# A change to a kernel

A Trainium2 kernel in Tile for eight cores. Each change is traced through the code before it is run; then its result is given, and at the end why.

## The inputs

From the reference program:

~~~python
kernel_name = 'mk_cond_resid_d2_seqx_r2_4a87ed'
_drawn_inputs = setup_float32
def setup_float32(seed: int=0):
    np.random.seed(seed)
    _w = jnp.asarray
    def _rec_inputs():
        import jax
        import jax.numpy as jnp
        _rk = jax.random.key(0)
        x = -0.000125 + 0.9999 * jax.random.normal(jax.random.fold_in(_rk, 1), (4, 1024, 512), jnp.float32)
        _lenS = 1024 - jax.random.randint(jax.random.fold_in(_rk, 7), (4,), 0, max(1, 1024 // 4) + 1, jnp.int32)
        _lenS2 = 1024 - jax.random.randint(jax.random.fold_in(_rk, 8), (4,), 0, max(1, 1024 // 4) + 1, jnp.int32)
        cond_1024 = 0.00513981 + 1.0024 * jax.random.normal(jax.random.fold_in(_rk, 11), (4, 512), jnp.float32)
        return (x, cond_1024)
    x, cond_1024 = _rec_inputs()
    def _L0_cond_setup():
        import jax, jax.numpy as jnp
        import numpy as np
        IN_FEATURES = 512
        OUT_FEATURES = 512
        BATCH = 32
        SEQ = 512
        EPS = 1e-08
        key = jax.random.key(0)
        k1, k2, k3 = jax.random.split(key, 3)
        Efou = jax.random.normal(k1, (BATCH, SEQ, IN_FEATURES), dtype=jnp.float32)
        y = jax.random.normal(k2, (BATCH, IN_FEATURES), dtype=jnp.float32)
        weight = jax.random.normal(k3, (IN_FEATURES, OUT_FEATURES), dtype=jnp.float32)
        return {'Efou': Efou, 'y': y, 'weight': weight}
    _L0_cond_all = _L0_cond_setup()
    _L0_cond_in = {k: v for k, v in _L0_cond_all.items() if k in ('weight',)}
    del _L0_cond_all
    def _L1_cond_setup():
        import jax, jax.numpy as jnp
        import numpy as np
        D, HS, HE, E, K = (512, 1024, 512, 8, 2)
        B, T = (4, 512)
        N_SHARED = 1
        key = jax.random.key(0)
        ks = jax.random.split(key, 9)
        g = lambda k, shape, s: jax.random.normal(k, shape, jnp.float32) * s
        return {'x': g(ks[0], (B, T, D), 1.0), 't_emb': g(ks[1], (B, D), 1.0), 'router_W': g(ks[2], (2 * D, E), 0.01), 'router_bias': jnp.zeros((E,), jnp.float32), 'w1': g(ks[3], (D, HS), 0.02), 'w3': g(ks[4], (D, HS), 0.02), 'w2': g(ks[5], (HS, D), 0.02), 'W1e': g(ks[6], (E, D, HE), 0.02), 'W2e': g(ks[7], (E, HE, D), 0.02)}
    _L1_cond_all = _L1_cond_setup()
    _L1_cond_in = {k: v for k, v in _L1_cond_all.items() if k in ('router_W', 'router_bias', 'w1', 'w3', 'w2', 'W1e', 'W2e')}
    del _L1_cond_all
    return {'x': x, 'cond_1024': cond_1024, 'L0_cond_weight': _L0_cond_in['weight'], 'L1_cond_router_W': _L1_cond_in['router_W'], 'L1_cond_router_bias': _L1_cond_in['router_bias'], 'L1_cond_w1': _L1_cond_in['w1'], 'L1_cond_w3': _L1_cond_in['w3'], 'L1_cond_w2': _L1_cond_in['w2'], 'L1_cond_W1e': _L1_cond_in['W1e'], 'L1_cond_W2e': _L1_cond_in['W2e']}
def setup_float32(seed=0):
    import zlib
    import numpy as np
    out = dict(_drawn_inputs(seed))
    spreads = {'L1_cond_router_bias': (0.0, 0.769)}
    factors = {'L1_cond_router_W': 19.985}
    for name, (base, spread) in spreads.items():
        noise = np.random.default_rng([zlib.crc32(name.encode()), seed]).standard_normal(out[name].shape)
        drawn = base * np.exp(spread * noise) if base else spread * noise
        out[name] = jnp.asarray(drawn.astype(out[name].dtype))
    for name, factor in factors.items():
        out[name] = (out[name] * factor).astype(out[name].dtype)
    return out
def setup_inputs():
    return {k: jnp.asarray(v).astype(jnp.bfloat16) for k, v in setup_float32(0).items()}
~~~

## The kernel

This version passes the check below.

~~~python
from contextlib import ExitStack
from concourse import bass, mybir
from concourse.libnrt import PhysicalAddress, get_dma_mask_from_physical, logical_to_physical_core_id
BF = mybir.dt.bfloat16
F32 = mybir.dt.float32
U32 = mybir.dt.uint32
I32 = mybir.dt.int32
ALU = mybir.AluOpType
ACTF = mybir.ActivationFunctionType
AX = mybir.AxisListType
T = 512
NT = 4
K = 4
MAXT = 15
BASET = 10
LATE = 7
NP = 8
def input_shard_spec():
    return {
        "x": (("core_a", "core_b"), "hbm", None),
        "cond_1024": (("core_a", "core_b"), None),
    }
def kernel(tc, ins, outs):
    nc = tc.nc
    V = nc.vector
    x, cond = ins["x"], ins["cond_1024"]
    out = outs[0]
    W0d, W1d, W2d = ins["L0_cond_weight"], ins["L1_cond_W1e"], ins["L1_cond_W2e"]
    xd = nc.dram_tensor("x2_rows", [T, 512], BF)
    yd = nc.dram_tensor("y_rows", [2 * T, 512], BF)
    with ExitStack() as es:
        C = es.enter_context(tc.sbuf_pool(name="const", bufs=1))
        W = es.enter_context(tc.sbuf_pool(name="work", bufs=2))
        S4 = es.enter_context(tc.sbuf_pool(name="silu", bufs=6))
        WR = es.enter_context(tc.sbuf_pool(name="w1ring", bufs=4))
        R = es.enter_context(tc.sbuf_pool(name="routed", bufs=3))
        PS = es.enter_context(tc.psum_pool(name="ps", bufs=2))
        PT = es.enter_context(tc.psum_pool(name="pt", bufs=2))
        PH = es.enter_context(tc.psum_pool(name="ph", bufs=2))
        PY = es.enter_context(tc.psum_pool(name="py", bufs=2))
        early = ExitStack()
        E = early.enter_context(tc.sbuf_pool(name="early", bufs=1))
        xT = E.tile([128, K, T], BF, name="xT")
        w0 = E.tile([128, K, 512], BF, name="w0")
        c4 = C.tile([4, 128], BF, name="c4")
        def load_w0(eng, j):
            eng.dma_start(out=w0[:, 2 * j:2 * j + 2, :],
                          in_=W0d[256 * j:256 * j + 256, :].rearrange("(k p) c -> p k c", p=128))
        nc.sync.dma_start(out=c4[:], in_=cond[0, :].rearrange("(k p) -> k p", p=128))
        for j in range(2):
            load_w0(nc.sync, j)
            nc.sync.dma_start_transpose(out=xT[:, 2 * j:2 * j + 2, :], in_=x[0, :, 256 * j:256 * j + 256])
        rw = C.tile([128, 8, 8], BF, name="rw")
        nc.sync.dma_start(out=rw[:], in_=ins["L1_cond_router_W"].rearrange("(k p) e -> p k e", p=128))
        rb = C.tile([128, 8], BF, name="rb")
        nc.sync.dma_start(out=rb[:], in_=ins["L1_cond_router_bias"][:].unsqueeze(0).to_broadcast([128, 8]))
        w1 = C.tile([128, K, 1024], BF, name="w1")
        w3 = C.tile([128, K, 1024], BF, name="w3")
        for j in range(2):
            c = slice(512 * j, 512 * j + 512)
            nc.sync.dma_start(out=w1[:, :, c], in_=ins["L1_cond_w1"][:, c].rearrange("(k p) c -> p k c", p=128))
            nc.sync.dma_start(out=w3[:, :, c], in_=ins["L1_cond_w3"][:, c].rearrange("(k p) c -> p k c", p=128))
        w2 = C.tile([128, 8, 512], BF, name="w2")
        ET = mybir.EngineType
        pid = nc.sync.partition_id()
        order = ExitStack()
        order.enter_context(tc.manual_schedule(engines={ET.PE, ET.DVE, ET.Activation, ET.Pool, ET.SP}))
        wz = C.tile([128, 512], BF, name="wz")
        V.memset(wz[:], 0.0)
        ones1 = C.tile([128, 1], BF, name="ones1")
        V.memset(ones1[:], 1.0)
        onesM = C.tile([128, 128], BF, name="onesM")
        V.memset(onesM[:], 1.0)
        mhalf = C.tile([128, K], F32, name="mhalf")
        V.memset(mhalf[:], -0.5)
        ident = C.tile([128, 128], BF, name="ident")
        nc.gpsimd.affine_select(out=ident[:], in_=onesM[:], pattern=[[1, 128]], compare_op=ALU.is_equal,
                                fill=0.0, base=0, channel_multiplier=-1)
        wu = PY.tile([128, 512], F32, name="py")
        cps = PT.tile([128, K], BF, name="pt")
        for w in range(18):
            nc.tensor.matmul(wu[:, 0:256], wz[:, 0:128], wz[:, 0:256], start=True, stop=True)
            if w == 13:
                nc.tensor.transpose(cps[:, :], c4[:, :], ident[:4, :4])
        dummy = C.tile([128, 1], F32, name="dummy")
        nc.scalar.activation(dummy[:], wz[:, 0:1], ACTF.Sigmoid)
        cT = C.tile([128, K], F32, name="cT")
        V.tensor_copy(cT[:], cps[:, :])
        ys = C.tile([128, K], F32, name="ys")
        V.tensor_scalar(out=ys[:], in0=cT[:], scalar1=float(512.0 ** -0.5), scalar2=None, op0=ALU.mult)
        we = E.tile([128, K, 512], BF, name="we")
        sq = E.tile([128, K, 512], BF, name="sq")
        def make_we(k):
            V.tensor_scalar(out=we[:, k, :], in0=w0[:, k, :], scalar1=ys[:, k:k + 1], scalar2=None, op0=ALU.mult)
        for k in range(K):
            make_we(k)
            if k % 2 == 0:
                nc.scalar.activation(sq[:, k, :], w0[:, k, :], ACTF.Square, scale=ys[:, k:k + 1])
            else:
                V.tensor_tensor(out=sq[:, k, :], in0=we[:, k, :], in1=we[:, k, :], op=ALU.mult)
        cB = C.tile([128, K, 128], BF, name="cB")
        for k in range(K):
            nc.scalar.copy(cB[:, k, :], cT[:, k:k + 1].to_broadcast([128, 128]))
        ps4 = [P.tile([128, T], F32, name=n) for P, n in ((PT, "pt"), (PT, "pt"), (PH, "ph"), (PH, "ph"))]
        vps = PY.tile([128, K], F32, name="py")
        def norms(ks):
            for j in ks:
                for o in range(K):
                    nc.tensor.matmul(vps[:, o:o + 1], sq[:, j, o * 128:(o + 1) * 128], ones1[:, :], start=j == 0 and o == 0,
                                     stop=j == K - 1 and o == K - 1)
        for half_k in range(2):
            for o in range(K):
                for k in range(2 * half_k, 2 * half_k + 2):
                    nc.tensor.matmul(ps4[o][:, :], we[:, k, o * 128:(o + 1) * 128], xT[:, k, :], start=k == 0, stop=k == K - 1)
                if (half_k, o) == (0, 2):
                    norms(range(K))
        ve = C.tile([128, K], F32, name="ve")
        V.tensor_scalar(out=ve[:], in0=vps[:, :], scalar1=1e-8, scalar2=None, op0=ALU.add)
        d = C.tile([128, K], F32, name="d")
        nc.gpsimd.tensor_tensor(out=d[:], in0=ve[:], in1=mhalf[:], op=ALU.pow)
        def iota(name, shape, pattern, base=0, cm=0, dt=F32):
            t = C.tile(shape, dt, name=name)
            nc.gpsimd.iota(t[:], pattern=pattern, base=base, channel_multiplier=cm,
                           allow_small_or_imprecise_dtypes=True)
            return t
        iota8 = iota("iota8", [128, 8], [[1, 8]])
        iotaS = iota("iotaS", [128, 128], [[1, 128]], base=1, dt=BF)
        tneg = iota("tneg", [128, MAXT], [[-128, MAXT]], base=1)
        iotaT = iota("iotaT", [1, MAXT], [[1, MAXT]])
        iota512 = iota("iota512", [128, T], [[1, T]])
        thr = iota("thr", [128, 8, 4], [[0, 8], [128, 4]])
        MV = C.tile([128, NT, MAXT, 6], BF, name="MV")
        for j, step, base, cm in ((0, 0, 0, 1), (1, 128, 0, 0), (2, 0, 0, 0), (3, 0, 0, 1), (4, 128, -2048, 0)):
            nc.gpsimd.iota(MV[:, :, :, j:j + 1], pattern=[[step, NT], [0, MAXT], [0, 1]], base=base,
                           channel_multiplier=cm, allow_small_or_imprecise_dtypes=True)
        off = iota("off", [128, 2], [[2048, 2]])
        tri = C.tile([128, 128], BF, name="tri")
        nc.gpsimd.affine_select(out=tri[:], in_=onesM[:], pattern=[[1, 128]], compare_op=ALU.is_gt,
                                fill=0.0, base=0, channel_multiplier=-1)
        ut = C.tile([128, 8, 8], F32, name="ut")
        nc.gpsimd.memset(ut[:], 1.0)
        nc.gpsimd.affine_select(out=ut[:], in_=ut[:], pattern=[[1, 8], [-1, 8]], compare_op=ALU.is_ge,
                                fill=0.0, base=0, channel_multiplier=0)
        x2T = C.tile([128, K, T], BF, name="x2T")
        g = C.tile([128, 8, T], BF, name="g")
        sh = {}
        def shared_mm(h, w, pool, name, ks=range(K)):
            if (h, w) not in sh:
                sh[h, w] = pool.tile([128, T], F32, name=name)
            wt = w1 if w == 0 else w3
            for k in ks:
                nc.tensor.matmul(sh[h, w][:, :], wt[:, k, h * 128:(h + 1) * 128], x2T[:, k, :], start=k == 0, stop=k == K - 1)
        def shared_sig(h):
            sg = S4.tile([128, T], BF, name="sg")
            h1 = S4.tile([128, T], BF, name="h1")
            h3 = S4.tile([128, T], BF, name="h3")
            nc.scalar.activation(sg[:], sh[h, 0][:, :], ACTF.Sigmoid)
            nc.scalar.copy(h1[:], sh[h, 0][:, :])
            nc.scalar.copy(h3[:], sh[h, 1][:, :])
            def product():
                V.tensor_tensor(out=h1[:], in0=h1[:], in1=sg[:], op=ALU.mult)
                V.tensor_tensor(out=g[:, h, :], in0=h1[:], in1=h3[:], op=ALU.mult)
            return product
        def half(n):
            h, w = divmod(n, 2)
            shared_mm(h, w, PS, "ps")
            if w == 0:
                th = W.tile([128, T], F32, name="th")
                sl = W.tile([128, T], BF, name="slt")
                nc.scalar.activation(th[:], sh[h, 0][:, :], ACTF.Tanh, scale=0.5)
                V.scalar_tensor_tensor(out=sl[:], in0=th[:], scalar=1.0, in1=sh[h, 0][:, :], op0=ALU.add, op1=ALU.mult)
                sh[h, 2] = sl
            else:
                V.scalar_tensor_tensor(out=g[:, h, :], in0=sh[h, 1][:, :], scalar=0.5, in1=sh[h, 2][:], op0=ALU.mult, op1=ALU.mult)
        x2n = C.tile([128, NT, 512], BF, name="x2n")
        lp = PY.tile([128, NT, 8], F32, name="py")
        for i in range(NT):
            for k in range(K):
                nc.tensor.matmul(lp[:, i, :], cB[:, k, :], rw[:, 4 + k, :], start=i == 0 and k == 0, stop=False)
        tpn = {}
        def trans(i, ks=range(K)):
            if i not in tpn:
                tpn[i] = PT.tile([128, 512], BF, name="pt")
            for k in ks:
                nc.tensor.transpose(tpn[i][:, k * 128:(k + 1) * 128], x2T[:, k, i * 128:(i + 1) * 128], ident[:])
        mod = {}
        for o in range(1, K, 2):
            mod[o] = W.tile([128, T], BF, name="mod")
            nc.scalar.mul(mod[o][:], ps4[o][:, :], d[:, o:o + 1])
        for o in range(K):
            if o % 2 == 0:
                V.scalar_tensor_tensor(out=x2T[:, o, :], in0=ps4[o][:, :], scalar=d[:, o:o + 1], in1=xT[:, o, :],
                                       op0=ALU.mult, op1=ALU.add)
            else:
                V.tensor_tensor(out=x2T[:, o, :], in0=mod[o][:], in1=xT[:, o, :], op=ALU.add)
            for i in range(NT):
                nc.tensor.matmul(lp[:, i, :], x2T[:, o, i * 128:(i + 1) * 128], rw[:, o, :], start=False, stop=o == K - 1 and i == NT - 1)
            shared_mm(0, 0, PS, "ps", [o])
            shared_mm(1, 0, PS, "ps", [o])
        s = C.tile([128, NT, 8], F32, name="s")
        nc.scalar.activation(s[:], lp[:, :, :], ACTF.Sigmoid)
        trans(0)
        nc.scalar.copy(x2n[:, 0, :], tpn[0][:, :])
        trans(1)
        nc.scalar.copy(x2n[:, 1, :], tpn[1][:, :])
        shared_mm(0, 1, PH, "ph")
        mul = {0: shared_sig(0)}
        sel = C.tile([128, NT, 8], F32, name="sel")
        V.tensor_tensor(out=sel[:], in0=s[:], in1=rb[:].unsqueeze(1).to_broadcast([128, NT, 8]), op=ALU.add)
        m8 = C.tile([128, NT, 8], F32, name="m8")
        ix = C.tile([128, NT, 8], U32, name="ix")
        for i in range(NT):
            V.max(m8[:, i, :], sel[:, i, :])
        for i in range(NT):
            V.max_index(ix[:, i, :], m8[:, i, :], sel[:, i, :])
        OH = C.tile([128, 2, NT, 8], F32, name="OH")
        V.tensor_tensor(out=OH[:], in0=iota8[:].unsqueeze(1).unsqueeze(1).to_broadcast([128, 2, NT, 8]),
                        in1=ix[:, :, 0:2].rearrange("p i k -> p k i").unsqueeze(3).to_broadcast([128, 2, NT, 8]), op=ALU.is_equal)
        M = C.tile([128, NT, 8], BF, name="M")
        V.tensor_tensor(out=M[:], in0=OH[:, 0], in1=OH[:, 1], op=ALU.add)
        ct = PY.tile([128, 8], F32, name="py")
        rk = PY.tile([128, NT, 8], F32, name="py")
        for i in range(NT):
            nc.tensor.matmul(ct[:, :], onesM[:], M[:, i, :], start=i == 0, stop=i == NT - 1)
        for i in range(NT):
            nc.tensor.matmul(rk[:, i, :], tri[:], M[:, i, :], start=True, stop=i == 0)
            for j in range(i):
                nc.tensor.matmul(rk[:, i, :], onesM[:], M[:, j, :], start=False, stop=j == i - 1)
        trans(2)
        nc.scalar.copy(x2n[:, 2, :], tpn[2][:, :])
        trans(3)
        nc.scalar.copy(x2n[:, 3, :], tpn[3][:, :])
        tiles = BASET - LATE
        for k in range(2):
            nc.sync.dma_start(out=yd[k * T:k * T + 128 * tiles, :].rearrange("(i p) c -> p i c", p=128),
                              in_=wz[:].unsqueeze(1).to_broadcast([128, tiles, 512]))
        def load_shared_w2(j):
            c = slice(256 * j, 256 * j + 256)
            nc.sync.dma_start(out=w2[:, :, c], in_=ins["L1_cond_w2"][:, c].rearrange("(k p) c -> p k c", p=128))
        for j in range(2):
            if j == 1:
                load_shared_w2(0)
            nc.sync.dma_start(out=xd[j * 256:j * 256 + 256, :].rearrange("(i p) c -> p i c", p=128),
                              in_=x2n[:, 2 * j:2 * j + 2, :])
        shared_mm(1, 1, PH, "ph")
        mul[1] = shared_sig(1)
        nv = C.tile([128, 2, 8], F32, name="nv")
        gt = C.tile([128, 8, 4], F32, name="gt")
        V.tensor_tensor(out=gt[:], in0=ct[:, :].unsqueeze(2).to_broadcast([128, 8, 4]), in1=thr[:], op=ALU.is_gt)
        V.tensor_scalar(out=nv[:, 1, :], in0=ct[:, :], scalar1=0.0, scalar2=None, op0=ALU.is_gt)
        V.reduce_sum(nv[:, 0, :], gt[:], axis=AX.X)
        cq = C.tile([128, 2, 8, 8], F32, name="cq")
        cum = C.tile([128, 2, 8], F32, name="cum")
        V.tensor_tensor(out=cq[:], in0=ut[:].unsqueeze(1).to_broadcast([128, 2, 8, 8]),
                        in1=nv[:].unsqueeze(2).to_broadcast([128, 2, 8, 8]), op=ALU.mult)
        V.reduce_sum(cum[:], cq[:], axis=AX.X)
        regx = C.tile([1, MAXT], I32, name="regx")
        la = C.tile([1, 2, MAXT, 8], F32, name="la")
        regs = C.tile([1, 16], I32, name="regs")
        rege = C.tile([1, 8], I32, name="rege")
        regn = C.tile([1, 2], I32, name="regn")
        le = C.tile([1, 8, 8], F32, name="le")
        V.tensor_tensor(out=le[:], in0=cum[0:1, 1, :].unsqueeze(1).to_broadcast([1, 8, 8]),
                        in1=iota8[0:1, :].unsqueeze(2).to_broadcast([1, 8, 8]), op=ALU.is_le)
        V.tensor_tensor(out=la[:, 0], in0=cum[0:1, 0, :].unsqueeze(1).to_broadcast([1, MAXT, 8]),
                        in1=iotaT[:].unsqueeze(2).to_broadcast([1, MAXT, 8]), op=ALU.is_le)
        excl = C.tile([128, 8], F32, name="excl")
        V.tensor_tensor(out=excl[:], in0=cum[:, 0, :], in1=nv[:, 0, :], op=ALU.subtract)
        lasta = C.tile([1, 1], F32, name="lasta")
        V.tensor_scalar(out=lasta[:], in0=cum[0:1, 1, 7:8], scalar1=-1.0, scalar2=None, op0=ALU.add)
        ea = C.tile([1, 8], F32, name="ea")
        V.reduce_sum(ea[:], le[:], axis=AX.X)
        spos = C.tile([128, NT, 8], F32, name="spos")
        V.scalar_tensor_tensor(out=spos[:], in0=excl[:].unsqueeze(1).to_broadcast([128, NT, 8]), scalar=128.0,
                               in1=rk[:, :, :], op0=ALU.mult, op1=ALU.add)
        V.tensor_scalar(out=rege[:], in0=ea[:], scalar1=7.0, scalar2=None, op0=ALU.min)
        sp2 = C.tile([128, 2, NT, 8], F32, name="sp2")
        V.tensor_tensor(out=sp2[:], in0=OH[:], in1=spos[:].unsqueeze(1).to_broadcast([128, 2, NT, 8]), op=ALU.mult)
        slot = C.tile([128, 2, NT], F32, name="slot")
        V.reduce_sum(slot[:], sp2[:], axis=AX.X)
        V.tensor_tensor(out=la[:, 1], in0=la[:, 0], in1=nv[0:1, 1, :].unsqueeze(1).to_broadcast([1, MAXT, 8]), op=ALU.mult)
        V.tensor_copy(regn[:], cum[0:1, :, 7])
        dp = C.tile([128, 2, NT, MAXT], F32, name="dp")
        V.tensor_tensor(out=dp[:], in0=slot[:].unsqueeze(3).to_broadcast([128, 2, NT, MAXT]),
                        in1=tneg[:].unsqueeze(1).unsqueeze(1).to_broadcast([128, 2, NT, MAXT]), op=ALU.add)
        at = C.tile([1, 2, MAXT], F32, name="at")
        V.reduce_sum(at[:], la[:], axis=AX.X)
        hh = C.tile([128, 2, NT, MAXT], F32, name="hh")
        V.scalar_tensor_tensor(out=hh[:], in0=dp[:], scalar=128.0, in1=dp[:], op0=ALU.is_le, op1=ALU.mult)
        V.tensor_scalar(out=regx[:], in0=at[:, 0], scalar1=7.0, scalar2=None, op0=ALU.min)
        V.tensor_scalar(out=regs[:, 0:MAXT], in0=at[:, 1], scalar1=lasta[:], scalar2=None, op0=ALU.min)
        q = C.tile([128, NT, MAXT], F32, name="q")
        V.tensor_tensor(out=q[:], in0=hh[:, 0], in1=hh[:, 1], op=ALU.max)
        V.tensor_scalar(out=MV[:, :, :, 5], in0=hh[:, 1], scalar1=0.0, scalar2=512.0, op0=ALU.is_gt, op1=ALU.mult)
        early.close()
        G = es.enter_context(tc.sbuf_pool(name="gathered", bufs=BASET))
        L = es.enter_context(tc.sbuf_pool(name="late", bufs=1))
        Ps, ips, idfs, xgs, dsts = {}, {}, {}, {}, {}
        def onehot(t):
            Ps[t] = R.tile([128, NT, 128], BF, name="P")
            for i in range(NT):
                V.tensor_scalar(out=Ps[t][:, i, :], in0=iotaS[:], scalar1=q[:, i, t:t + 1], scalar2=None, op0=ALU.is_equal)
        def inverse(t):
            ips[t] = PY.tile([128, 2, 3], F32, name="py")
            for i in range(NT):
                nc.tensor.matmul(ips[t][:, :, :], Ps[t][:, i, :], MV[:, i, t, :], start=i == 0, stop=i == NT - 1)
        def gather(t):
            idfs[t] = R.tile([128, 2], F32, name="idf")
            V.reduce_sum(idfs[t][:], ips[t][:, :, :], axis=AX.X)
            idx = G.tile([128, 2], I32, name="idx")
            V.tensor_tensor(out=idx[:], in0=idfs[t][:], in1=off[:], op=ALU.add)
            dsts[t] = idx
            xgs[t] = G.tile([128, 512], BF, name="xg")
            nc.gpsimd.indirect_dma_start(xgs[t][:], None, xd[:, :], bass.IndirectOffsetOnAxis(ap=idx[:, :1], axis=0))
        W2s = C.tile([128, 8, K, 512], BF, name="W2s")
        nact, W1t, puts, ylate, spread, lputs, dstl = [], {}, [], {}, {}, {}, {}
        bound = 2 * T - 1
        def behind(reg, t):
            ra = R.tile([1, 1], I32, name="ra")
            V.scalar_tensor_tensor(out=ra[:], in0=idfs[t][0:1, 0:1], scalar=0.0, in1=reg, op0=ALU.mult, op1=ALU.add)
            return ra[:]
        def fetch(dst, dram, src, **kw):
            ev = nc.sync.value_load(src, min_val=0, max_val=7)
            nc.sync.dma_start(out=dst, in_=dram[bass.ds(ev, 1)].rearrange("o (k p) c -> p (o k) c", p=128), **kw)
        def load_w1(t, after=None):
            W1t[t] = WR.tile([128, K, 512], BF, name="W1t")
            src = rege[0:1, 0:1] if t == 0 else regx[0:1, t:t + 1]
            fetch(W1t[t][:], W1d, src if after is None else behind(src, after))
        def load_w2(a, after=None):
            if a and not nact:
                nact.append(nc.sync.value_load(regn[0:1, 1:2]))
            src = rege[0:1, a:a + 1]
            fetch(W2s[:, a], W2d, src if after is None else behind(src, after), **({"cond": nact[0] > a} if a else {}))
        st = {}
        def transposed(src, name):
            tp = PT.tile([128, K, 128], BF, name="pt")
            for k in range(K):
                nc.tensor.transpose(tp[:, k, :], src[:, k * 128:(k + 1) * 128], ident[:])
            dst = R.tile([128, K, 128], BF, name=name)
            V.tensor_copy(dst[:], tp[:, :, :])
            return dst
        def stage_a(t):
            if t:
                v = nc.tensor.value_load(regs[0:1, t:t + 1], min_val=0, max_val=min(t, 7))
                st[t] = [W2s[:, bass.ds(v, 1)]]
            else:
                st[t] = [W2s[:, 0:1]]
            st[t].append(transposed(xgs[t], "xgT"))
        def stage_b(t):
            ph = PH.tile([128, K, 128], F32, name="ph")
            for h in range(K):
                for k in range(K):
                    nc.tensor.matmul(ph[:, h, :], W1t[t][:, k, h * 128:(h + 1) * 128], st[t][1][:, k, :],
                                     start=k == 0, stop=k == K - 1)
            held = BASET - 2 <= t < BASET
            he = L.tile([128, K, 128], BF, name=f"he{t}") if held else R.tile([128, K, 128], BF, name="he")
            nc.scalar.activation(he[:], ph[:, :, :], ACTF.Gelu)
            st[t].append(he)
        def scatter(t, rows, at, apart):
            put = nc.gpsimd.indirect_dma_start(yd[:, :], bass.IndirectOffsetOnAxis(ap=at, axis=0), rows[:], None,
                                               bounds_check=bound, oob_is_err=False)
            for other in apart:
                tc.declare_no_dep(put.ins, other.ins, reason="the rows of two tiles are disjoint")
            return put
        def stage_d(t):
            held = BASET - 2 <= t < BASET
            py = PS.tile([128, 512], F32, name="ps") if held else PY.tile([128, 512], F32, name="py")
            for h in range(K):
                nc.tensor.matmul(py[:, :], st[t][2][:, h, :], st[t][0][:, :, h, :], start=h == 0, stop=h == K - 1)
            late = LATE <= t < BASET
            y = L.tile([128, 512], BF, name=f"y{t}") if t < BASET else R.tile([128, 512], BF, name="y")
            nc.scalar.copy(y[:], py[:, :])
            if late:
                ylate[t] = y
            else:
                puts.append(scatter(t, y, dsts[t][:, 1:2], puts + list(lputs.values())))
        def late_scatter(t):
            lputs[t] = scatter(t, ylate[t], dstl[t][:], puts + list(lputs.values()))
        def steady(t, t0, t1):
            stage_b(t)
            if t > t0:
                stage_d(t - 1)
            if t + 2 < t1:
                stage_a(t + 2)
        def last_block(a, b):
            ps = []
            for wt in (w1, w3):
                p = PT.tile([128, b - a], F32, name="pt")
                for k in range(K):
                    nc.tensor.matmul(p[:, :], wt[:, k, 896:1024], x2T[:, k, a:b], start=k == 0, stop=k == K - 1)
                ps.append(p)
            th = W.tile([128, b - a], F32, name="th7")
            sl = W.tile([128, b - a], BF, name="sl7")
            nc.scalar.activation(th[:], ps[0][:, :], ACTF.Tanh, scale=0.5)
            def product():
                V.scalar_tensor_tensor(out=sl[:], in0=th[:], scalar=1.0, in1=ps[0][:, :], op0=ALU.add, op1=ALU.mult)
                V.scalar_tensor_tensor(out=g[:, 7, a:b], in0=ps[1][:, :], scalar=0.5, in1=sl[:], op0=ALU.mult, op1=ALU.mult)
            return product
        nhalf = [12]
        def fill():
            half(nhalf[0])
            nhalf[0] += 1
        load_w1(0)
        load_w2(0)
        onehot(0)
        onehot(1)
        shared_mm(2, 0, PS, "ps")
        shared_mm(2, 1, PH, "ph")
        mul[2] = shared_sig(2)
        shared_mm(3, 0, PS, "ps")
        inverse(0)
        gather(0)
        onehot(2)
        load_w1(1, 0)
        shared_mm(3, 1, PH, "ph")
        mul[3] = shared_sig(3)
        inverse(1)
        gather(1)
        onehot(3)
        load_w2(1, 1)
        shared_mm(4, 0, PS, "ps")
        inverse(2)
        gather(2)
        onehot(4)
        load_w1(2, 2)
        shared_mm(4, 1, PH, "ph")
        mul[4] = shared_sig(4)
        inverse(3)
        gather(3)
        onehot(5)
        load_w2(2, 3)
        shared_mm(5, 0, PS, "ps")
        inverse(4)
        stage_a(0)
        gather(4)
        onehot(6)
        load_w1(3, 4)
        shared_mm(5, 1, PH, "ph")
        mul[5] = shared_sig(5)
        nc.scalar.activation(dummy[:], wz[:, 0:1], ACTF.Gelu)
        inverse(5)
        gather(5)
        onehot(7)
        load_w2(3, 5)
        stage_b(0)
        inverse(6)
        gather(6)
        stage_a(1)
        onehot(8)
        inverse(7)
        gather(7)
        onehot(9)
        fill()
        stage_b(1)
        inverse(8)
        gather(8)
        stage_a(2)
        for t in range(4, BASET):
            load_w1(t)
            if t < 8:
                load_w2(t)
        load_shared_w2(1)
        stage_d(0)
        inverse(9)
        gather(9)
        fill()
        for t in range(LATE, BASET):
            early_tok = R.tile([128, 1], F32, name="early_tok")
            V.tensor_scalar(out=early_tok[:], in0=idfs[t][:, 0:1], scalar1=128.0 * (t - LATE + 1), scalar2=2048.0,
                            op0=ALU.is_lt, op1=ALU.mult)
            dstl[t] = C.tile([128, 1], I32, name=f"dstl{t}")
            V.scalar_tensor_tensor(out=dstl[t][:], in0=early_tok[:], scalar=2048.0, in1=idfs[t][:, 1:2], op0=ALU.add, op1=ALU.add)
        stage_b(2)
        stage_a(3)
        mul[0]()
        stage_d(1)
        stage_b(3)
        stage_a(4)
        mul[1]()
        stage_d(2)
        stage_a(5)
        gq = C.tile([128, 2, NT, 8], F32, name="gq")
        V.tensor_tensor(out=gq[:], in0=OH[:], in1=s[:].unsqueeze(1).to_broadcast([128, 2, NT, 8]), op=ALU.mult)
        ss = C.tile([128, 2, NT], F32, name="ss")
        V.reduce_sum(ss[:], gq[:], axis=AX.X)
        dn = C.tile([128, NT], F32, name="dn")
        V.tensor_tensor(out=dn[:], in0=ss[:, 0], in1=ss[:, 1], op=ALU.add)
        ok = C.tile([128, NT], F32, name="ok")
        V.tensor_scalar(out=ok[:], in0=dn[:], scalar1=1e-9, scalar2=None, op0=ALU.is_gt)
        hf = C.tile([128, NT], F32, name="hf")
        V.tensor_scalar(out=hf[:], in0=ok[:], scalar1=-0.5, scalar2=0.5, op0=ALU.mult, op1=ALU.add)
        rc = C.tile([128, NT], F32, name="rc")
        V.tensor_scalar(out=rc[:], in0=dn[:], scalar1=1e-9, scalar2=None, op0=ALU.add)
        V.reciprocal(rc[:], rc[:])
        V.tensor_tensor(out=rc[:], in0=rc[:], in1=ok[:], op=ALU.mult)
        gate = C.tile([128, 2, NT], F32, name="gate")
        V.tensor_tensor(out=gate[:], in0=ss[:], in1=rc[:].unsqueeze(1).to_broadcast([128, 2, NT]), op=ALU.mult)
        V.tensor_tensor(out=gate[:], in0=gate[:], in1=hf[:].unsqueeze(1).to_broadcast([128, 2, NT]), op=ALU.add)
        GL = C.tile([128, 2, NT, BASET - LATE], F32, name="GL")
        for k in range(2):
            V.scalar_tensor_tensor(out=GL[:, k], in0=hh[:, k, :, LATE:BASET], scalar=0.0,
                                   in1=gate[:, k].unsqueeze(2).to_broadcast([128, NT, BASET - LATE]), op0=ALU.is_gt, op1=ALU.mult)
        GS = C.tile([128, NT, BASET - LATE], BF, name="GS")
        V.tensor_tensor(out=GS[:], in0=GL[:, 0], in1=GL[:, 1], op=ALU.add)
        V.tensor_scalar(out=gate[:], in0=gate[:], scalar1=1.0 / 3.0, scalar2=None, op0=ALU.mult)
        for t in range(4, BASET - 1):
            if t - 2 in mul:
                mul[t - 2]()
            steady(t, 0, BASET)
            if t == 6:
                ntv = nc.values_load(regn[0:1, 0:1])
            if t == 5:
                gsp = PT.tile([128, BASET - LATE], F32, name="pt")
                for u in range(LATE, BASET):
                    for i in range(NT):
                        nc.tensor.matmul(gsp[:, u - LATE:u - LATE + 1], Ps[u][:, i, :], GS[:, i, u - LATE:u - LATE + 1],
                                         start=i == 0, stop=i == NT - 1)
                gs = C.tile([128, BASET - LATE], F32, name="gs")
                V.tensor_copy(gs[:], gsp[:, :])
                for u in range(LATE, BASET):
                    spread[u] = L.tile([128, T], BF, name=f"spread{u}")
                    V.tensor_scalar(out=spread[u][:], in0=iota512[:], scalar1=idfs[u][:, 0:1],
                                    scalar2=gs[:, u - LATE:u - LATE + 1], op0=ALU.is_equal, op1=ALU.mult)
        stage_b(BASET - 1)
        stage_d(BASET - 2)
        def extra(t0, t1):
            for t in range(t0, t1):
                load_w1(t)
                onehot(t)
                inverse(t)
                gather(t)
            stage_a(t0)
            stage_a(t0 + 1)
            for t in range(t0, t1):
                steady(t, t0, t1)
            stage_d(t1 - 1)
        with tc.If(ntv > BASET):
            extra(BASET, BASET + 2)
            with tc.If(ntv > BASET + 2):
                extra(BASET + 2, MAXT)
        late_scatter(LATE)
        late_scatter(BASET - 2)
        last_block(0, 256)()
        stage_d(BASET - 1)
        late_scatter(BASET - 1)
        mine = [C.tile([128, 256], BF, name=f"mine{j}") for j in range(NP)]
        every = [C.tile([128, 7, 256], BF, name=f"every{j}") for j in range(NP)]
        rows = yd[:, :].rearrange("(k i p) c -> i p k c", k=2, i=NT)
        yc = [L.tile([128, 2, 512], BF, name="yc0")]
        for i in range(1, NT, 2):
            ycs = WR.tile([128, 2, 2, 512], BF, name="W1t")
            yc += [ycs[:, 0], ycs[:, 1]]
        def load_rows(eng, i, c):
            load = eng.dma_start(out=yc[i][:, :, c], in_=rows[i][:, :, c])
            for t in range(LATE + i, BASET):
                tc.declare_no_dep(load.ins, lputs[t].ins, reason="the rows for these tokens stay out of this scatter")
        pre = [W.tile([128, 512], F32, name="pre") if i < 2 else None for i in range(NT)]
        def add_rows(i, k, c):
            if pre[i] is None:
                pre[i] = W.tile([128, 512], F32, name="pre")
            V.scalar_tensor_tensor(out=pre[i][:, c], in0=yc[i][:, k, c], scalar=gate[:, k, i:i + 1],
                                   in1=pre[i][:, c] if k else x2n[:, i, c], op0=ALU.mult, op1=ALU.add)
        lo, hi, whole = slice(0, 256), slice(256, 512), slice(0, 512)
        load_rows(nc.sync, 0, lo)
        load_rows(nc.sync, 0, hi)
        load_rows(nc.sync, 1, whole)
        load_rows(nc.scalar, 2, whole)
        load_rows(nc.scalar, 3, whole)
        pj = {}
        def piece(j, last=True):
            i, c = j // 2, (lo, hi)[j % 2]
            p = pj[j] = (PS if i % 2 else PY).tile([128, 256], F32, name="ps" if i % 2 else "py")
            for h in range(7):
                nc.tensor.matmul(p[:, :], g[:, h, i * 128:(i + 1) * 128], w2[:, h, c], start=h == 0, stop=False)
            for u in range(LATE + i, BASET):
                nc.tensor.matmul(p[:, :], spread[u][:, i * 128:(i + 1) * 128], ylate[u][:, c], start=False, stop=False)
            nc.tensor.matmul(p[:, :], g[:, 7, i * 128:(i + 1) * 128], w2[:, 7, c], start=False, stop=True)
        def result(j):
            i, c = j // 2, (lo, hi)[j % 2]
            V.scalar_tensor_tensor(out=mine[j][:], in0=pj[j][:, :], scalar=1.0 / 3.0, in1=pre[i][:, c],
                                   op0=ALU.mult, op1=ALU.add)
        piece(0)
        add_rows(0, 0, lo)
        add_rows(0, 1, lo)
        result(0)
        piece(1)
        add_rows(0, 0, hi)
        add_rows(0, 1, hi)
        result(1)
        piece(2)
        add_rows(1, 0, whole)
        add_rows(1, 1, whole)
        result(2)
        for i in (2, 3):
            add_rows(i, 0, whole)
            piece(2 * i - 1)
            result(2 * i - 1)
            block = last_block(i * 128, i * 128 + 128)
            block()
            piece(2 * i)
            add_rows(i, 1, whole)
            result(2 * i)
        piece(7)
        result(7)
        order.close()
        ov = out[:, :, :].flatten().rearrange("(r i p h c) -> i h p r c", r=8, i=NT, p=128, h=2)
        with tc.collective(replica_groups=[list(range(8))], shared_outs=[e[:] for e in every], sems=NP) as cc:
            for arm in tc.SwitchCoreId([mybir.EngineType.Pool], n=128):
                rank = arm.logical % 8
                root = logical_to_physical_core_id(arm.logical - rank, arm.node_id_4, trn_type="TRN2")
                if rank:
                    to = PhysicalAddress.from_phys(root, arm.node_id_4)
                    mask = get_dma_mask_from_physical(arm.pa.phys, root)
                    for j in range(NP):
                        cc.remote_dma(every[j][:, rank - 1, :], mine[j][:], remote_sem=cc.sems[j], pid=to.pnc,
                                      routing_id=to.rid, dma_engine_mask=mask)
                else:
                    cc.wait_entry_barrier(synchronizes=[])
                    inc = 0
                    for r in range(1, 8):
                        src = logical_to_physical_core_id(arm.logical + r, arm.node_id_4, trn_type="TRN2")
                        inc += bin(get_dma_mask_from_physical(src, root)).count("1")
                    for j in range(NP):
                        cc.wait_inc(cc.sems[j], inc, acquire=[every[j][:]])
        with tc.If(pid == 0):
            for j in range(NP):
                nc.sync.dma_start(out=ov[j // 2, j % 2, :, 1:8, :], in_=every[j][:])
                nc.sync.dma_start(out=ov[j // 2, j % 2, :, 0, :], in_=mine[j][:])
~~~

## The check

Each version is built for the chip and then run in the instruction-level simulator with its race detector on. The run must end, and the outputs must be finite and agree with the reference within bounds. A version can fail by a data race, a semaphore race, a deadlock, NaN or inf, wrong values, a read of memory that it has not written, or a refusal by the build. The simulator fills memory that was never written with NaN and refuses most reads of bytes that still belong to an earlier tile. Tile gives a tile its slot at its first write; tiles of one tag take their slots in the order in which the code first writes them, while other ready work may be reordered; a deadlock over slots is found when the kernel is built.

## Change 1, to the kernel above

~~~diff
--- before.py
+++ after.py
@@ -14,6 +14,7 @@
 MAXT = 15
 BASET = 10
 LATE = 7
+XBAR = range(5, 10)
 NP = 8
 def input_shard_spec():
     return {
@@ -331,7 +332,7 @@
                 nact.append(nc.sync.value_load(regn[0:1, 1:2]))
             src = rege[0:1, a:a + 1]
             fetch(W2s[:, a], W2d, src if after is None else behind(src, after), **({"cond": nact[0] > a} if a else {}))
-        st = {}
+        st, xgT = {}, {}
         def transposed(src, name):
             tp = PT.tile([128, K, 128], BF, name="pt")
             for k in range(K):
@@ -345,7 +346,7 @@
                 st[t] = [W2s[:, bass.ds(v, 1)]]
             else:
                 st[t] = [W2s[:, 0:1]]
-            st[t].append(transposed(xgs[t], "xgT"))
+            st[t].append(xgT[t] if t in XBAR else transposed(xgs[t], "xgT"))
         def stage_b(t):
             ph = PH.tile([128, K, 128], F32, name="ph")
             for h in range(K):
@@ -455,14 +456,17 @@
         inverse(8)
         gather(8)
         stage_a(2)
+        stage_d(0)
+        inverse(9)
+        gather(9)
         for t in range(4, BASET):
             load_w1(t)
+            if t + 1 in XBAR:
+                xgT[t + 1] = G.tile([128, K, 128], BF, name="xgt")
+                nc.sync.dma_start_transpose(out=xgT[t + 1][:], in_=xgs[t + 1][:])
             if t < 8:
                 load_w2(t)
         load_shared_w2(1)
-        stage_d(0)
-        inverse(9)
-        gather(9)
         fill()
         for t in range(LATE, BASET):
             early_tok = R.tile([128, 1], F32, name="early_tok")
~~~

### Trace

1. The hunks, in order.
 - A constant `XBAR = range(5, 10)` is added.
 - A dict `xgT` is added beside `st`.
 - `stage_a(t)` takes `xgT[t]` for t in 5..9 instead of calling `transposed`, which used a PT bank, four PE transposes and one DVE copy.
 - `stage_d(0)`, `inverse(9)` and `gather(9)` move ahead of the load loop. The loop gains a tile of tag `xgt`, [128, 4, 128] BF, in pool `G` (`bufs=BASET`, 10), and an SP transpose from `xgs[t + 1]`.
 - The old place of the three calls is emptied.

2. Who writes each name first? The loop runs t = 4..9. At t=4 it transposes `xgs[5]`, at t=8 `xgs[9]`, and at t=9, 10 is outside XBAR. `gather(9)` now precedes the loop, so `xgs[9]` exists. `stage_a(5)` comes after the loop. The `extra` tiles 10..14 still use `transposed`. All names are defined.

3. Is the layout right? The input is [128 rows, 512] and the output [128, 4, 128]. The passing call maps [512, 256] to [128, 2, 512], giving out[p, k, row] = in[row, 128k+p]. The new call gives the same form, which is what `st[t][1][:, k, :]` needs: feature on partitions, token on columns. The dtype is 2-byte, the row count 128 is a multiple of 16, the destination is SBUF and SP issues it. These meet the Trainium skill's DMA transpose constraints.

4. Can two transpose streams overlap? Every transpose is issued by `nc.sync`, and the gathers on Pool do not transpose. There is one stream, so the corruption case does not arise.

5. Can SP's fixed order close a cycle with the four `W1t` slots? `load_w1(4)` waits for `stage_b(0)`, which is earlier on PE. The transpose for 5 waits for `gather(5)`. `load_w1(5)` waits for `stage_b(1)`. `load_w1(8)` waits for `stage_b(4)`, then transpose 9 follows. `load_w1(9)` waits for `stage_b(5)`, whose `xgT[5]` and `W1t[5]` are both earlier on SP. `stage_b(9)` needs `W1t[9]` and `xgT[9]`, both free by then. No cycle.

6. Do the moved calls disturb PSUM? `stage_d(0)` takes a `py` bank after `ips[8]`, then `inverse(9)` takes the next after `ips[7]` is reduced. `fill()` uses `ps`. The order among these tags is unchanged, and `W2s[:, 0:1]` was loaded far earlier. Dropping five `pt` tiles only shortens that ring's use.

7. Does the new tag fit? Ten slots of 4·128·2 = 1024 bytes add 10240 bytes, although only five tiles are made. The whole sum is needed, padded to 32 bytes.
 - C, large: w1, w3, w2 24576; x2T, g, x2n 16384; W2s 32768; mine 4096; every 8·3584 = 28672; wz 1024; cB 1024; iota512 2048. Total 110592.
 - C, small: through `ut` 2976; s, sel, m8, ix, OH, M, nv, gt 1024; cq, cum, regx 640; la 960; regs, rege, regn 128; le 256; excl, lasta, ea 96; spos, sp2, slot 416; dp, at, hh, q 1344; dstl 96; the gate group 608. Total 8544. C is 119136.
 - W: (2048 + 1024 + 1024 + 1024 + 512 + 2048)·2 = 15360.
 - S4: 3072·6 = 18432.
 - WR: 4096·4 = 16384.
 - R: P, xgT, he, y at 1024 each, plus idf, ra, early_tok at 32 each, times 3 = 12576.
 Together these make 181888.

8. `early` (16384) closes before G and L open. G was 10240 + 320 = 10560. L holds he8, he9 (2048), y0..y9 (10240), spread7..9 (3072) and yc0 (2048) = 17408. The old total is 209856. The Trainium skill's SBUF page gives 224 KiB less 16 KiB of descriptor scratch, about 208 KiB or 212992 bytes, so the passing kernel fits with 3136 left. The new total is 220096, which is 7104 above that.

9. Could something be reclaimed? `R`'s `xgT` tag stays because `extra` and tiles 0..4 use it. C, R, WR, S4 and W remain open when G and L are entered. Nothing in the diff shrinks a pool, and the overshoot exceeds any padding error in step 7.

10. Weighing: dataflow, layout and slot order hold. The space total is schedule-independent and met at build, before any run. The remaining doubt is the exact usable limit and whether all ten slots are reserved. The forecast is a build refusal for lack of SBUF.

Verdict before the run: the build refuses it (chance of passing: 17 in 100).

### Result

The version was refused by the build.

~~~text
ValueError: Not enough space for pool "late" with 17 kb per partition, max_allocated=0 in MemoryType.SB. There was 9.90625 kb per partition left
Pool allocated at kernel.py:339
~~~

## Trying a fix

Steps 7 and 8 found this fault: pool "late" is `L`, its 17 kb are their 17408 bytes, and the 9.90625 kb left are 10144 bytes, 7264 short. Five `xgt` slots would still miss by 2144, so the patch puts the tiles in existing slots: those of spent `xg` tiles.

~~~diff
--- before.py
+++ after.py
@@ -463,5 +463,5 @@
             load_w1(t)
             if t + 1 in XBAR:
-                xgT[t + 1] = G.tile([128, K, 128], BF, name="xgt")
+                xgT[t + 1] = G.tile([128, K, 128], BF, name="xg")
                 nc.sync.dma_start_transpose(out=xgT[t + 1][:], in_=xgs[t + 1][:])
             if t < 8:
~~~

Tag `xg` keeps ten slots of 1024 bytes, so 10240 bytes return and `L` fits with 2976 spare. Transposes 5 to 9 then wait at most for the readers in `stage_a(0)` to `stage_a(4)`. For 8 and 9 those come later in the code, but `load_w1(7)` and `load_w1(8)`, earlier on SP, already wait for `stage_b(3)` and `stage_b(4)`. No cycle is added. The remaining risk is the SBUF-sourced transpose. Chance of passing: 77 in 100.

The patched version passed the check.

The run confirms that the reused `xg` slots fit and that the SBUF-sourced transposes pass the check; the patched version was not run on a chip. The patch cures the shortage and keeps the change. Any new wait of a transpose on a `stage_a` is already implied by the `load_w1(t)` before it on SP. `L`, with one tag per early `y` tile, is another place to save, but not alone: `y0` to `y6` are 7168 bytes, 96 short of the 7264. With five `xgt` slots, three of those `y` slots would cover the 2144.

## Why change 1 failed

Under one tag, tiles share the tag's `bufs` slots, and those slots are reserved in full, however few tiles are made. This is the pool's own rule. Before the change tiles 5 to 9 went through `transposed`, whose `xgT` tag in `R` holds three slots and is needed for other tiles anyway, so they cost no space of their own.

On a chip. The build refuses this version, so no program exists and nothing reaches a chip.

The trace in hindsight. The forecast was right, and by the real cause. Steps 7 and 8 decided it.

Step 8 is false in "7104 above that" and "3136 left". By the message the shortage is 7264 and the original spare 2976. The tile sums recount correctly; the printed code does not account for the other 160 bytes.

Step 6 is false in "takes the next after `ips[7]` is reduced". `PY` has two slots, so `stage_d(0)` takes the bank of `ips[7]` and `inverse(9)` that of `ips[8]`.

The result settles both doubts of step 10: five slots would have left 15264 bytes, not 10144, and the usable limit lies close to 208 KiB. Step 9 looked for pools to shrink and passed over slots that are already spent; the patched version uses those.

To carry over. When a tile with a new tag is put into a multi-buffered pool, charge its size times the tag's `bufs`, not times the tiles made, and add up every pool open at the same time. Where the margin is within a few hundred bytes, allow for space the printed code does not show. Before reserving more, look for a tag with slots at least as large whose tiles are already spent, and check that the wait for their last readers closes no cycle.
